# A change to a kernel

A Trainium2 kernel in raw Bass. Each change is traced through the code before it is run; then its result is given, and at the end why.

## The kernel

This version passes the check below. Parts that the changes do not touch are left out, as marked.

~~~python
from contextlib import ExitStack
import concourse.bass as bass
from concourse import mybir
ALU = mybir.AluOpType
ACT = mybir.ActivationFunctionType
AX = mybir.AxisListType
F32 = mybir.dt.float32
F16 = mybir.dt.float16
I32 = mybir.dt.int32
U32 = mybir.dt.uint32
P = 128
SLOTS = 32
# ... lines 13 to 24 left out
NORM_BESIDE, SCALE_BESIDE = 2, 3
DIAG_BESIDE = {3: (6,), 5: (7,)}
BOUND_BESIDE, FIT_BESIDE = 4, 5
DOWN_ORDER = (3, 2, 0, 1)
MIXED_BEFORE = 2
MIX_BESIDE = (1, 2, 3, 4, 5, 6, 7, 8, 9, 10, 11, 12, 12, 13)
SUMS_AT = (4, 8, 12, 15)
ROWS_AT = (17, 19, 21, 23)
# ... lines 33 to 38 stand in the diff
def down_turns(p):
    return [p - UNITS_BESIDE] if UNITS_BESIDE <= p < UNITS_BESIDE + 16 else []
def down_evicts(p):
# ... lines 42 to 47 stand in the diff
    BATCH, SEQ = x.shape
    DH = gamma.shape[0]
    H = D // DH
    INTER = w_up.shape[0]
    DC = D // P
    FT = INTER // P
    T = 512
    NB = BATCH * SEQ // T
    QUADS = H // 4
    GROUPS = 2 * INTER // 512
    UNITS = GROUPS * DC
    D_UNITS = FT
    PARAMS = 8 * 16
    assert VOCAB == P and SEQ == 256 and D == 512 and DH == 32 and FT == 16 and T == 2 * SEQ
    x_rows = x.rearrange("(n s) t -> n (s t)", s=2)
    x_cols = x.rearrange("(n s) (c p) -> n p (s c)", s=2, p=P)
    out_rows = out.rearrange("(n s) (c p) d -> n (s c) p d", s=2, p=P)
    def rows(v, n):
        return v.rearrange("(a n) -> a n", a=1).broadcast_to([P, n])
    def in_rows(v):
        return v.rearrange("(c p) -> c p", p=P)
    ctx = ExitStack()
    with ctx:
        def sb(name, shape, dt=F32):
            return ctx.enter_context(nc.sbuf_tensor(name, shape, dt))
# ... lines 73 to 78 stand in the diff
        val = sb("val", [P, 2, H, DH + 1], F16)
        wo_t = sb("wo_t", [P, 2, DC, D], F16)
        c16 = sb("c16", [P, 640], F16)
        ident16, cum0, cum1 = c16[:, 0:128], c16[:, 128:384], c16[:, 384:512]
        iota_row = c16[:, 512:640]
        hada16 = sb("hada16", [P, P], F16)
        su_b = sb("su_b", [P, D])
        ccol = sb("ccol", [P, 3])
        eps_col, iota_col = ccol[:, 0:2], ccol[:, 2:3]
        hid = sb("hid", [P, 2, FT, T], F16)
        xT = sb("xT", [P, 2, DC, T], F16)
        h1 = sb("h1", [P, 2, 4, D])
        oT = sb("oT", [P, QUADS, 2, T], F16)
        prod = sb("prod", [P, 2, T])
# ... lines 93 to 102 stand in the diff
        sg = sb("sg", [P, T])
        x16 = sg[:, :].bitcast(F16).rearrange("p (l d) -> p l d", l=2)
        a32 = sb("a32", [P, T])
        h_row = sb("h_row", [P, D])
        o_out = [a32, a32, a32, h_row]
        o16 = h_row[:, :].bitcast(F16).rearrange("p (l d) -> p l d", l=2)
        zr = sb("zr", [P, 4, 4])
        bn = sb("bn", [P, 6])
        mv = sb("mv", [P, 2])
        ve = sb("ve", [P, 4])
        rstd = sb("rstd", [P, 4])
        mhalf = sb("mhalf", [P, 64])
        pc = sb("pc", [P, 52])
        su_d, ws_u, ws_g, ws_d = pc[:, 0:FT], pc[:, FT:2 * FT], pc[:, 2 * FT:3 * FT], pc[:, 3 * FT:3 * FT + DC]
        sc = sb("sc", [P, 2 * FT])
        kap = sb("kap", [P, FT])
        vn = sb("vn", [P, 16])
        gl = sb("gl", [P, 16])
# ... lines 121 to 123 left out
        HID = [words(hid[:, i // 2, 8 * (i % 2):8 * (i % 2) + 8, :].rearrange("p a b -> p (a b)")) for i in range(4)]
        GU = [words(wgu[:, n, :, :, :].rearrange("p a b c -> p (a b c)")) for n in range(GROUPS)]
        WD = [words(wd[:, i, :, :, :, :].rearrange("p q a b c -> p (q a b c)")) for i in range(DC)]
        OT, XT = [words(t[:, :, :, :].rearrange("p a b c -> p (a b c)")) for t in (oT, xT)]
        P16 = words(p16[:, :, :, :].rearrange("p a b c -> p (a b c)"))
# ... lines 129 to 136 left out
        raw = [v.rearrange("p (k i d) -> p k i d", k=DC, d=P) for v in GU]
        gb, stat = cnt[:, 0:64], cnt[:, 64:192]
# ... lines 139 to 147 left out
        banks = [ctx.enter_context(nc.psum_tensor(f"bank{i}", [P, 512], F32)) for i in range(8)]
        GATE, UP = banks[0:2], banks[2:4]
        Y = banks[0:4]
        PICK = banks[4:6]
        COUNT = banks[7]
        HEADS = [banks[6 + i][:, 0:8 * (DH + 1)].rearrange("p (i d) -> p i d", d=DH + 1) for i in range(2)]
        WOUT = banks[6:8]
# ... lines 155 to 158 left out
        VT, PROJ, QKV, QK_TURN, SCORE = banks[6], banks[7], [banks[7], banks[6], banks[1]], banks[4:6], banks[4:8]
        names = """c_land e_land nw_land p_land w_land0 w_land1 w_land2 w_land3 par_land h_stored
        gu_land0 gu_land1 gu_land2 gu_land3 gu_land4 gu_land5 gu_land6 gu_land7 d_land0 d_land1 d_land2 d_land3
        ids_land idc_land hrow_land stored
        dve_step pool_step
        emb_ss emb_n t_ready t_copied vt_ready vt_copied proj_ready tok_ready x1_ready qk_ready v_ready
        prm_ready prm_copied hada16_ready
        feat_ready score_ready a_sq a_hi a_lo v_hi v_lo wo_hi wo_lo wo_scale wo_sum
        wv_sq wv_ss wv_diag wo_sq pow_asked pow_given qk_turned qk_copied
# ... lines 168 to 173 stand in the diff
        xc_done xhada_ready xThi_done xT_done
        gate_ready up_ready silu_done a_done ah_done al_done y_ready y_done y_last_done""".split()
        S = {n: sem(n) for n in names}
        def column(n):
            return 4 * (n // 2) + FT * (n % 2)
        def pair_columns(v, g):
            return v[:, :].rearrange("p (w c) -> p w c", w=2)[:, :, 4 * g:4 * g + 4]
# ... lines 181 to 183 left out
        def _(sp):
# ... lines 185 to 192 left out
            def gu_load(n):
                w, g = (w_up if n % 2 else w_gate), n // 2
                for i in range(4):
                    rows_of_tile = w[512 * g + P * i:512 * g + P * i + P, :].rearrange("p (k d) -> p k d", k=DC)
                    nc.sync.dma_start(raw[n][:, :, i, :], rows_of_tile).then_inc(S[f"gu_land{n}"], 16)
# ... lines 198 to 201 left out
            nc.sync.dma_start(ids_b[:, :], x_rows[0:1, :].broadcast_to([P, T])).then_inc(S["ids_land"], 16)
            nc.sync.dma_start(ids_c[:, :], x_cols[0, :, :]).then_inc(S["idc_land"], 16)
            small_load(2)
            gu_load(0)
            gu_load(1)
            small_load(3)
            down_load(3)
            for n in range(2, GROUPS):
                gu_load(n)
            down_load(2)
            sp.wait_ge(S["qk_ready"], 1)
# ... lines 213 to 222 stand in the diff
                nc.sync.dma_start(ids_c[:, :], x_cols[n, :, :]).then_inc(S["idc_land"], 16)
            def o_turn(n, q):
                if n and q == 0:
                    sp.wait_ge(S["wo_ready"], 4 * n)
                sp.wait_ge(S["ol_done"], QUADS * n + q + 1)
                nc.sync.dma_start_transpose(oT[:, q, :, :].rearrange("p l (m t) -> p (l m) t", t=P),
                                            o16.rearrange("p l d -> p (l d)")).then_inc(S["oT_done"], 16)
            def x_turn(n, m):
                sp.wait_ge(S["xl_done"], 4 * n + m + 1)
                if n or m:
                    sp.wait_ge(S["xhada_ready"], 4 * n + m)
                nc.sync.dma_start_transpose(xn16.rearrange("p (k t) -> p k t", t=P),
                                            x16.rearrange("p l d -> p (l d)")).then_inc(S["xc_done"], 16)
# ... lines 236 to 247 stand in the diff
                    if m < 3:
                        sp.wait_ge(S["y_done"], 3 * b + m + 1)
                    else:
                        sp.wait_ge(S["y_last_done"], b + 1)
                    nc.sync.dma_start(out_rows[b, m, :, :], o_out[m][:, :])\
# ... lines 253 to 262 stand in the diff
                block_io(b, b + 2 if b + 2 < NB else None, b + 1 if b + 1 < NB else None)
            sp.wait_ge(S["stored"], 16 * 4 * NB)
            sp.wait_ge(S["h_stored"], 16)
        @block.gpsimd
        def _(pool):
            steps = [0]
            def link(ins):
# ... lines 270 to 286 left out
            power(vn[:, 4:8], vn[:, 0:4]).then_inc(S["wv_diag"], 1)
            for i in range(2):
                pool.wait_ge(S["pow_asked"], 4 + i)
                power(stat[:, 96 + 16 * i:112 + 16 * i], stat[:, 64 + 16 * i:80 + 16 * i]).then_inc(S["pow_given"], 1)
            pair_power(0)
            pool.wait_ge(S["wo_scale"], 2)
            power(red[:, 3:4], red[:, 2:3]).then_inc(S["wo_scale"], 1)
# ... lines 294 to 301 stand in the diff
                pool.wait_ge(S["h_stored"], 16)
                pool.wait_ge(S["idc_land"], 16)
                pool.wait_ge(S["score_ready"], 1)
                for m in range(4):
                    nc.gpsimd.indirect_dma_start(h1[:, 0, m, :], None, h_table,
                                                 bass.IndirectOffsetOnAxis(ids_c[:, m:m + 1].bitcast(U32), axis=0))\
                        .then_inc(S["hrow_land"], 16)
            first_rows()
            def attend(n, s):
                if s in SUMS_AT:
                    q = SUMS_AT.index(s)
                    pool.wait_ge(S["oh_done"], QUADS * n + q + 1)
                    nc.gpsimd.tensor_tensor(o16[:, 1, :], wide[:, :], o16[:, 0, :], ALU.subtract)\
                        .then_inc(S["ol_done"], 1)
                if s in ROWS_AT and not first(n):
                    m = ROWS_AT.index(s)
                    pool.wait_ge(S["h_stored"], 16)
                    pool.wait_ge(S["wo_ready"], 4 * n + 1)
                    pool.wait_ge(S["h1_done"], 4 * n + m)
                    nc.gpsimd.indirect_dma_start(h_row[:, :], None, h_table,
                                                 bass.IndirectOffsetOnAxis(ids_c[:, m:m + 1].bitcast(U32), axis=0))\
                        .then_inc(S["hrow_land"], 16)
                if s in WO_AT:
                    m = WO_AT.index(s)
                    pool.wait_ge(S["ve_done"], 4 * n + m + 1)
                    power(rstd[:, m:m + 1], ve[:, m:m + 1]).then_inc(S["rstd_done"], 1)
            def feed(b, s):
                if s < FT:
                    pool.wait_ge(S["ah_done"], FT * b + s + 1)
                    nc.gpsimd.tensor_tensor(hid[:, 1, s, :], a32[:, :], hid[:, 0, s, :], ALU.subtract)\
# ... lines 332 to 337 stand in the diff
                if s == BOUND_AT + 2:
                    bound_power(0)
            def pair(b, s):
                if s:
                    product(b + 1, s)
# ... lines 343 to 352 stand in the diff
                if s == BOUND_BESIDE + 1:
# ... lines 354 to 360 stand in the diff
                feed(NB - 1, s)
        @block.vector
        def _(dve):
            steps = [0]
            def link(ins):
                steps[0] += 1
                ins.then_inc(S["dve_step"], 1)
                dve.wait_ge(S["dve_step"], steps[0])
            def power_of_two(dst, src):
                return nc.vector.tensor_scalar(dst.bitcast(U32), src.bitcast(U32), EXPONENT, None, ALU.bitwise_and)
            def butterfly(t, v):
                nc.vector.tensor_tensor(t[:, :, 0, :], v[:, :, 0, :], v[:, :, 1, :], ALU.add)
                return nc.vector.tensor_tensor(t[:, :, 1, :], v[:, :, 0, :], v[:, :, 1, :], ALU.subtract)
# ... lines 374 to 383 left out
            def group_diag(n):
# ... lines 385 to 387 left out
                elif n == 1:
                    dve.wait_ge(S["t_ready"], 16)
                nc.vector.tensor_tensor(gu_diags[n], ident.rearrange("p (a b) -> p a b", a=1).broadcast_to([P, 4, P]),
                                        rn[:, c].rearrange("p (a b) -> p a b", b=1).broadcast_to([P, 4, P]), ALU.mult)\
                    .then_inc(S["gu_diag"], 1)
            def unit(u, bank):
                dve.wait_ge(S["w_hi"], u + 1)
                nc.vector.tensor_tensor(wgu[:, u // 4, u % 4, 1, :], bank[:, :], wgu[:, u // 4, u % 4, 0, :],
                                        ALU.subtract).then_inc(S["w_lo"], 1)
            def down_mix(k):
# ... lines 398 to 402 left out
                elif k > MIXED_BEFORE and k % 4 == 0:
# ... lines 404 to 407 left out
                link(nc.vector.tensor_tensor(v[:, :, 1, :], v[:, :, 0, :], v[:, :, 1, :], ALU.subtract))
                nc.vector.scalar_tensor_tensor(v[:, :, 0, :], v[:, :, 0, :], 2.0, v[:, :, 1, :], ALU.mult, ALU.subtract)\
                    .then_inc(S["d_mix"], 1)
            def down_unit(v):
# ... lines 412 to 414 left out
                nc.vector.scalar_tensor_tensor(w[:, 1, :], D_HADA[:, :], s_w[:, half:half + 1], w[:, 0, :],
                                               ALU.mult, ALU.subtract).then_inc(S["d_lo"], 1)
# ... lines 417 to 420 left out
            def half_terms(i):
                c, cu = slice(8 * i, 8 * i + 8), slice(FT + 8 * i, FT + 8 * i + 8)
# ... lines 423 to 432 left out
            def half_scale(i):
                dve.wait_ge(S["bound_pow"], i + 1)
                c, cu = slice(8 * i, 8 * i + 8), slice(FT + 8 * i, FT + 8 * i + 8)
# ... lines 436 to 450 left out
                link(nc.vector.tensor_scalar(s_w, s_w, 2.0 ** 9, None, ALU.mult))
                link(nc.vector.tensor_tensor(gl[:, 12:13], gl[:, 12:13], gl[:, 8:9], ALU.mult))
                link(nc.vector.reciprocal(gl[:, 15:16], gl[:, 12:13]))
                nc.vector.tensor_scalar(k_d, gl[:, 15:16], 2.0 ** -24 / INTER ** 0.5, None, ALU.mult).then_inc(S["bound_done"], 1)
            def down_scale():
                dve.wait_ge(S["turned"], UNITS)
                for i in range(4):
# ... lines 458 to 474 stand in the diff
            link(nc.vector.memset(ones, 1.0))
            nc.vector.memset(val[:, 0, :, DH:DH + 1], 1.0)
            nc.vector.memset(val[:, 1, :, DH:DH + 1], 0.0).then_inc(S["v_lo"], 1)
            dve.wait_ge(S["emb_ss"], 1)
            nc.vector.tensor_scalar(stat[:, 0:1], stat[:, 10:11], 1.0 / D, 1e-6, ALU.mult, ALU.add).then_inc(S["pow_asked"], 1)
            dve.wait_ge(S["nw_land"], 16)
            dve.wait_ge(S["pow_given"], 1)
# ... lines 482 to 485 left out
            nc.vector.tensor_scalar(stat[:, 2:3], stat[:, 11:12], 1.0 / D, 1e-6, ALU.mult, ALU.add).then_inc(S["pow_asked"], 1)
# ... lines 487 to 491 left out
            nc.vector.tensor_scalar(stat[:, 4:5], mv[:, 1:2], 1e-5, None, ALU.add).then_inc(S["pow_asked"], 1)
            dve.wait_ge(S["pow_given"], 3)
            nc.vector.tensor_scalar(x1, h_tok, mv[:, 0:1], stat[:, 5:6], ALU.subtract, ALU.mult).then_inc(S["x1_ready"], 1)
# ... lines 495 to 498 left out
            def heads(v, n=H):
                return v.rearrange("p (h d) -> p h d", d=DH)
            def wide_row(v):
                return v.rearrange("p (a d) -> p a d", a=1).broadcast_to([P, H, DH])
            def per_head(v):
                return v.rearrange("p (h a) -> p h a", a=1).broadcast_to([P, H, DH])
            def features(i):
# ... lines 506 to 509 left out
                link(nc.vector.tensor_tensor(heads(b), heads(a), wide_row(gb[:, 32:64]), ALU.add))
                link(nc.vector.reduce_sum(mean, heads(b), AX.X))
                link(nc.vector.tensor_scalar(mean, mean, 1.0 / DH, None, ALU.mult))
                link(nc.vector.tensor_tensor(heads(a), heads(b), per_head(mean), ALU.subtract))
                link(nc.vector.tensor_tensor(b, a, a, ALU.mult))
                link(nc.vector.reduce_sum(var, heads(b), AX.X))
                nc.vector.tensor_scalar(var, var, 1.0 / DH, 1e-5, ALU.mult, ALU.add).then_inc(S["pow_asked"], 1)
# ... lines 517 to 526 left out
            for rt in range(DC):
                last = nc.vector.tensor_scalar(v_diag[:, rt, :], ident, vn[:, 4 + rt:5 + rt], None, ALU.mult)
            last.then_inc(S["wv_diag"], 1)
# ... lines 530 to 538 left out
            att_v = att[:, :, :, :].rearrange("p l (q j) v -> p l j q v", j=4)
            for j in range(4):
                dve.wait_ge(S["a_hi"], j + 1)
                nc.vector.scalar_tensor_tensor(att_v[:, 1, j, :, :], sq[:, j, :].rearrange("p (q v) -> p q v", v=P), 32.0,
                                               att_v[:, 0, j, :, :], ALU.mult, ALU.subtract).then_inc(S["a_lo"], 1)
            dve.wait_ge(S["v_hi"], 1)
            nc.vector.scalar_tensor_tensor(val[:, 1, :, 0:DH], heads(QKV[2][:, :]), V_TOP, val[:, 0, :, 0:DH],
                                           ALU.mult, ALU.subtract).then_inc(S["v_lo"], 1)
# ... lines 547 to 552 left out
                link(power_of_two(gl[:, 2:3], red[:, 3:4]))
                link(nc.vector.tensor_scalar(vn[:, 0:4], vn[:, 8:12], gl[:, 2:3], 2.0 ** 15, ALU.mult, ALU.mult))
                link(nc.vector.reciprocal(gl[:, 4:5], gl[:, 2:3]))
                nc.vector.tensor_scalar(k_o, gl[:, 4:5], 2.0 ** -15 / V_TOP, None, ALU.mult).then_inc(S["wo_scale"], 1)
            def wo_low(k):
                dve.wait_ge(S["wo_hi"], k + 1)
                nc.vector.scalar_tensor_tensor(wo_t[:, 1, k, :], TURN_SMALL[16 + k][:, :], vn[:, k:k + 1], wo_t[:, 0, k, :],
                                               ALU.mult, ALU.subtract).then_inc(S["wo_lo"], 1)
# ... lines 561 to 573 stand in the diff
                    dve.wait_ge(S["heads_ready"], i + 1)
                    for k in range(2):
                        z = HEADS[k][:, :, DH:DH + 1].rearrange("p (m h) a -> p m (h a)", m=2)
                        last = nc.vector.tensor_tensor(zr[:, 2 * k:2 * k + 2, :], z,
                                                       eps_col.rearrange("p (m a) -> p m a", a=1).broadcast_to([P, 2, 4]),
                                                       ALU.add)
                    last.then_inc(S["den_done"], 1)
# ... lines 581 to 584 left out
                    for k in range(2):
                        last = nc.vector.tensor_tensor(
                            wide[:, 256 * k:256 * k + 256].rearrange("p (i d) -> p i d", d=DH), HEADS[k][:, :, 0:DH],
                            zr[:, 2 * k:2 * k + 2, :].rearrange("p m (h a) -> p (m h) a", a=1).broadcast_to([P, 8, DH]),
                            ALU.mult)
                    last.then_inc(S["o_done"], 1)
                if s in X_LOW_AT:
                    m = X_LOW_AT.index(s)
                    i = 4 * n + m
                    dve.wait_ge(S["xh_done"], i + 1)
                    nc.vector.scalar_tensor_tensor(x16[:, 1, :], wide[:, :], rstd[:, m:m + 1], x16[:, 0, :],
                                                   ALU.mult, ALU.subtract).then_inc(S["xl_done"], 1)
                if s in X_MIX_AT:
                    m = X_MIX_AT.index(s)
# ... lines 599 to 601 left out
                    nc.vector.tensor_tensor(xT[:, 1, :, c], PICK[1][:, :].rearrange("p (k t) -> p k t", t=P), xT[:, 0, :, c],
                                            ALU.subtract).then_inc(S["xT_done"], 1)
                if s in WO_AT:
                    m = WO_AT.index(s)
                    i = 4 * n + m
                    dve.wait_ge(S["wo_ready"], i + 1)
                    dve.wait_ge(S["hrow_land"], 64 if isinstance(n, int) and n == 0 else 16 * (i + 1))
                    row = h1[:, n % 2, m, :] if isinstance(n, int) else h1[:, bass.ds(n % 2, 1), m, :].rearrange("p a d -> p (a d)")
                    resid = row if isinstance(n, int) and n == 0 else h_row[:, :]
                    nc.vector.scalar_tensor_tensor(row, WOUT[m % 2][:, :], k_o, resid, ALU.mult, ALU.add)\
# ... lines 612 to 619 left out
                    nc.vector.tensor_scalar(ve[:, m:m + 1], mv[:, 1:2], 1e-5, None, ALU.add).then_inc(S["ve_done"], 1)
                    dve.wait_ge(S["xl_done"], i)
                    dve.wait_ge(S["ol_done"], QUADS * n + QUADS)
                    nc.vector.scalar_tensor_tensor(wide[:, :], row, mv[:, 0:1], su_b[:, :], ALU.subtract, ALU.mult)\
# ... lines 624 to 628 left out
            def feed(b, s, bank):
                if s < FT:
                    i = FT * b + s
# ... lines 632 to 637 left out
            def finish(b, m):
                i = 4 * b + m
                dve.wait_ge(S["y_ready"], i + 1)
                if m:
                    dve.wait_ge(S["stored"], 16 * i)
                nc.vector.scalar_tensor_tensor(o_out[m][:, :], Y[m][:, :], k_d,
                                               h1[:, bass.ds(b % 2, 1), m, :].rearrange("p a d -> p (a d)"),
                                               ALU.mult, ALU.add).then_inc(S["y_done" if m < 3 else "y_last_done"], 1)
# ... lines 646 to 711 left out
            with dve.Fori(1, NB - 1) as b:
# ... lines 713 to 724 left out
            for s in range(SLOTS):
                feed(NB - 1, s, UP[s % 2])
            for m in range(4):
                finish(NB - 1, m)
        @block.scalar
        def _(act):
            squares = {}
            def square_sum(dst, src, name, unused=sg[:, :], **kw):
                if squares:
                    act.wait_ge(S[squares["last"]], squares[squares["last"]])
                squares[name] = squares.get(name, 0) + 1
                squares["last"] = name
                out = unused if len(src.shape) == 2 else unused.rearrange("p (k d) -> p k d", d=src.shape[2])
                nc.scalar.activation(out, src, ACT.Square, accum_out=dst, **kw).then_inc(S[name], 1)
            def copy(dst, src, **kw):
                return nc.scalar.activation(dst, src, ACT.Copy, **kw)
            def gu_square(n, i):
# ... lines 742 to 745 left out
                square_sum(ss[:, column(n) + i:column(n) + i + 1], raw[n][:, :, i, :], "gu_ss",
# ... lines 747 to 755 left out
            def unit(u, bank):
                act.wait_ge(S["turned"], u + 1)
                copy(wgu[:, u // 4, u % 4, 0, :], bank[:, :]).then_inc(S["w_hi"], 1)
# ... lines 759 to 765 left out
            def small_copy(u):
                act.wait_ge(S["t_ready"], u + 1)
                copy(small_t[u // 4][:, u % 4, :], TURN_SMALL[u][:, :]).then_inc(S["t_copied"], 1)
            act.wait_ge(S["vt_ready"], 1)
            copy(xTf, VT[:, :]).then_inc(S["vt_copied"], 1)
# ... lines 771 to 777 left out
            nc.scalar.dma_start(h_table, h_tok).then_inc(S["h_stored"], 16)
            act.wait_ge(S["vt_ready"], 2)
            copy(xTf, VT[:, :]).then_inc(S["vt_copied"], 1)
# ... lines 781 to 788 left out
            def qk_copy(i):
                act.wait_ge(S["qk_turned"], i + 1)
                copy(qkT[:, 512 * i:512 * i + 512], QK_TURN[i][:, :]).then_inc(S["qk_copied"], 1)
# ... lines 792 to 799 left out
            act.wait_ge(S["h_stored"], 16)
            act.wait_ge(S["score_ready"], 1)
            att_v = att[:, :, :, :].rearrange("p l (q j) v -> p l j q v", j=4)
            for j in range(4):
                nc.scalar.activation(sq[:, j, :], SCORE[j][:, :], ACT.Square).then_inc(S["a_sq"], 1)
                act.wait_ge(S["a_sq"], j + 1)
                copy(att_v[:, 0, j, :, :], sq[:, j, :].rearrange("p (q v) -> p q v", v=P), scale=32.0).then_inc(S["a_hi"], 1)
            act.wait_ge(S["v_ready"], 1)
            copy(val[:, 0, :, 0:DH], QKV[2][:, :].rearrange("p (h d) -> p h d", d=DH), scale=V_TOP).then_inc(S["v_hi"], 1)
            def wo_high(k):
                if k == 0:
                    act.wait_ge(S["wo_scale"], 4)
                act.wait_ge(S["t_ready"], 17 + k)
                copy(wo_t[:, 0, k, :], TURN_SMALL[16 + k][:, :], scale=vn[:, k:k + 1]).then_inc(S["wo_hi"], 1)
            def product(n, s):
                if s == 0:
                    act.wait_ge(S["count_ready"], n + 1)
                    act.wait_ge(S["p_done"], H * n)
                    copy(cnt[:, :], COUNT[:, :]).then_inc(S["count_copied"], 1)
# ... lines 819 to 827 stand in the diff
                    act.wait_ge(S["o_done"], QUADS * n + q + 1)
                    if not (isinstance(n, int) and n == 0 and q == 0):
                        act.wait_ge(S["oT_done"], 16 * (QUADS * n + q))
                    copy(o16[:, 0, :], wide[:, :]).then_inc(S["oh_done"], 1)
                if s in X_MIX_AT:
                    m = X_MIX_AT.index(s)
                    act.wait_ge(S["xhada_ready"], 4 * n + m + 1)
                    if m == 0:
                        act.wait_ge(S["up_ready"], FT * n)
                    copy(xT[:, 0, :, m * P:(m + 1) * P], PICK[1][:, :].rearrange("p (k t) -> p k t", t=P))\
                        .then_inc(S["xThi_done"], 1)
            def x_high(n, s):
                if s - 1 in WO_AT:
                    m = WO_AT.index(s - 1)
                    act.wait_ge(S["xm_done"], 4 * n + m + 1)
                    act.wait_ge(S["rstd_done"], 4 * n + m + 1)
                    if not (isinstance(n, int) and n == 0 and m == 0):
                        act.wait_ge(S["xc_done"], 16 * (4 * n + m))
                    copy(x16[:, 0, :], wide[:, :], scale=rstd[:, m:m + 1]).then_inc(S["xh_done"], 1)
            def down_copy(v):
# ... lines 848 to 850 left out
                copy(wt[:, v % 2, :], D_TURN[:, :]).then_inc(S["d_copied"], 1)
            def down_unit(v):
# ... lines 853 to 855 left out
                half = v % 4 // 2
                copy(wd[:, DOWN_ORDER[v // 4], v % 4, 0, :, :].rearrange("p f d -> p (f d)"), D_HADA[:, :],
                     scale=s_w[:, half:half + 1]).then_inc(S["d_hi"], 1)
            def feed(b, s, bank, between=()):
                if s < FT:
                    i = FT * b + s
                    act.wait_ge(S["gate_ready"], i + 1)
# ... lines 863 to 868 stand in the diff
                x_high(0, s)
                product(0, s)
                if s < 2:
                    wo_high(2 * s)
                    wo_high(2 * s + 1)
                for u in units_of_slot(s):
                    unit(u, TURN[u % 4])
# ... lines 876 to 884 left out
            for s in range(SLOTS):
# ... lines 886 to 907 left out
                elif s < 6:
                    down_square(2 + (s - 2) // 2, 2 * (s % 2))
                    down_square(2 + (s - 2) // 2, 2 * (s % 2) + 1)
            act.wait_ge(S["y_ready"], 4)
            act.wait_ge(S["stored"], 64)
            with act.Fori(1, NB - 1) as b:
# ... lines 914 to 922 left out
                act.wait_ge(S["y_ready"], 4 * b + 4)
                act.wait_ge(S["stored"], 64 * b + 64)
            for s in range(SLOTS):
                feed(NB - 1, s, GATE[s % 2])
                feed_high(NB - 1, s)
        @block.tensor
        def _(pe):
            mm = nc.tensor.matmul
            def turn(bank, pieces, rights, done):
                for i in range(4):
                    if rights is None:
                        last = nc.tensor.transpose(bank[:, i * P:(i + 1) * P], pieces(i), ident)
                    else:
                        last = mm(bank[:, i * P:(i + 1) * P], pieces(i), rights(i), start=True, stop=True)
                last.then_inc(done, 1)
            def split_mm(dst, w, v, first, final):
                mm(dst, w[0], v[0], start=first, stop=False)
                mm(dst, w[0], v[1], start=False, stop=False)
                return mm(dst, w[1], v[0], start=False, stop=final)
            def turn_unit(u, bank):
# ... lines 943 to 945 left out
                turn(bank, lambda i: raw[n][:, k, i, :], lambda i: gu_diags[n][:, i, :], S["turned"])
# ... lines 947 to 955 left out
            def bound_sum(i):
                pe.wait_ge(S["bound_asked"], i + 1)
                mm(SUMS[:, i:i + 1], ones, st4[:, 8 + i:9 + i], start=True, stop=True).then_inc(S["bound_sum"], 1)
# ... lines 959 to 968 left out
            def down_hada(v):
# ... lines 970 to 974 left out
                mm(D_HADA[:, :], hada, wt[:, v % 2, :], start=True, stop=True).then_inc(S["d_hada"], 1)
# ... lines 976 to 1000 left out
            for k in range(DC):
                last = mm(PROJ[:, :], xTf[:, k * P:(k + 1) * P], small_t[0][:, k, :], start=(k == 0), stop=(k == DC - 1))
            last.then_inc(S["proj_ready"], 1)
# ... lines 1004 to 1010 left out
            for i in range(2):
                pe.wait_ge(S["t_copied"], 8 + 4 * i)
                for k in range(DC):
                    last = mm(QKV[i][:, :], xTf[:, k * P:(k + 1) * P], small_t[1 + i][:, k, :],
                              start=(k == 0), stop=(k == DC - 1))
                last.then_inc(S["qk_ready"], 1)
# ... lines 1017 to 1026 left out
            for q in range(QUADS):
                for j in range(4):
                    r = slice(DH * j, DH * j + DH)
                    last = mm(SCORE[j][:, q * P:(q + 1) * P], qkT[r, q * P:(q + 1) * P],
                              qkT[r, 512 + q * P:512 + (q + 1) * P], start=True, stop=True)
            last.then_inc(S["score_ready"], 1)
            small_unit(15)
            pe.wait_ge(S["t_copied"], 16)
            for k in range(DC):
                last = mm(QKV[2][:, :], xTf[:, k * P:(k + 1) * P], small_t[3][:, k, :], start=(k == 0), stop=(k == DC - 1))
            last.then_inc(S["v_ready"], 1)
            pe.wait_ge(S["prm_copied"], 1)
# ... lines 1039 to 1044 stand in the diff
                    if isinstance(n, int) and n == 0:
# ... lines 1046 to 1063 stand in the diff
                    q = SUMS_AT.index(s)
                    pe.wait_ge(S["pl_done"], H * n + 4 * q + 4)
                    if not (isinstance(n, int) and n == 0 and q == 0):
                        pe.wait_ge(S["o_done"], QUADS * n + q)
                    if q == 0:
                        pe.wait_ge(S["count_copied"], n + 1)
                    for m in range(4):
                        for j in range(4):
# ... lines 1072 to 1078 stand in the diff
                    m = X_MIX_AT.index(s)
                    pe.wait_ge(S["xc_done"], 16 * (4 * n + m + 1))
                    pe.wait_ge(S["xT_done"], 4 * n + m)
                    if isinstance(n, int) and n == 0 and m == 0:
                        pe.wait_ge(S["hada16_ready"], 1)
                    mm(PICK[1][:, :], hada16[:, :], xn16[:, 0:512], start=True, stop=False)
                    mm(PICK[1][:, :], hada16[:, :], xn16[:, 512:1024], start=False, stop=True).then_inc(S["xhada_ready"], 1)
                if s in WO_AT:
                    m = WO_AT.index(s)
                    if m == 0:
                        pe.wait_ge(S["oT_done"], 16 * (QUADS * n + QUADS))
# ... lines 1090 to 1093 left out
                    for k in range(DC):
                        last = split_mm(WOUT[m % 2][:, :], [oT[:, k, i, c] for i in range(2)],
                                        [wo_t[:, i, k, :] for i in range(2)], k == 0, k == DC - 1)
                    last.then_inc(S["wo_ready"], 1)
            def feed_half(s, half, bank, done):
                n = 2 * (s // 4) + half
                c = slice(P * (s % 4), P * (s % 4) + P)
                for k in range(DC):
                    last = split_mm(bank[:, :], [wgu[:, n, k, l, c] for l in range(2)],
                                    [xT[:, l, k, :] for l in range(2)], k == 0, k == DC - 1)
                last.then_inc(done, 1)
            def feed_down(b, s):
                m, part = (s - FT) // 4, (s - FT) % 4
                if m == 0:
                    pe.wait_ge(S["al_done"], FT * b + 4 * part + 4)
                    if part == 0:
                        pe.wait_ge(S["silu_done"], FT * b + FT - 1)
                        pe.wait_ge(S["a_done"], FT * b + FT - 1)
                if m == 1 and part == 0:
                    pe.wait_ge(S["a_done"], FT * b + FT)
                c = slice(m * P, m * P + P)
                for f in range(4 * part, 4 * part + 4):
                    last = split_mm(Y[m][:, :].rearrange("p (a d) -> p a d", d=P), [hid[:, l, f, c] for l in range(2)],
                                    [wd[:, :, f // 4, l, f % 4, :] for l in range(2)], f == 0, f == FT - 1)
                if part == 3:
                    last.then_inc(S["y_ready"], 1)
            def feed(b, s):
                if s < FT:
                    i = FT * b + s
                    if s == 0:
                        pe.wait_ge(S["xT_done"], 4 * b + 4)
                    if s == 1 and isinstance(b, int):
# ... lines 1126 to 1149 left out
            for s in range(SLOTS):
                if s < FT:
                    if s == 0:
                        pe.wait_ge(S["xT_done"], 4)
# ... lines 1154 to 1179 left out
                else:
                    if s == FT:
                        down_hada(15)
                    if s < FT + 4:
                        pe.wait_ge(S["d_lo"], 13 + s - FT)
# ... lines 1185 to 1187 left out
            with pe.Fori(1, NB - 1) as b:
# ... lines 1189 to 1192 left out
            for s in range(SLOTS):
                feed(NB - 1, s)
# ... lines 1195 to 1197 left out
def constants(seq):
# ... lines 1199 to 1206 left out
    half = np.concatenate([ident, causal[:P], causal[P:, P:], np.tile(np.arange(P), (P, 1))], axis=1)
    column = np.concatenate([(1e-5 * A_TOP * weight).reshape(-1, P).T, np.arange(P)[:, None]], axis=1)
    return {"c_square": np.concatenate([ident, hada], axis=1), "c_half": half.astype(np.float16),
            "c_column": column.astype(np.float32)}
def kernel(**inputs):
# ... lines 1212 to 1219 left out
    for name, a in given.items():
        arrays[f"in_{name}"] = a
        args.append(nc.dram_tensor(f"in_{name}", a.shape, mybir.dt.from_np(a.dtype), kind="ExternalInput").ap())
    shape = (batch, seq, given["L0_tok_emb_table"].shape[1])
    out = nc.dram_tensor("out", shape, F32, kind="ExternalOutput").ap()
    tower(nc, *args, out)
    return run_bass_kernel_spmd(nc, [arrays], core_ids=[0]).results[0]["out"]
~~~

## The check

Each version is built for the chip and then run in the instruction-level simulator with its race detector on. The run must end, and the outputs must be finite and agree with the reference within bounds. A version can fail by a data race, a semaphore race, a deadlock, NaN or inf, wrong values, a read of memory that it has not written, or a refusal by the build. The simulator fills memory that was never written with NaN and refuses most reads of bytes that still belong to an earlier tile.

## Change 1, to the kernel above

~~~diff
--- before.py
+++ after.py
@@ -33,6 +33,7 @@
 WO_AT = (18, 20, 22, 24)
 X_LOW_AT = (20, 22, 24, 26)
 X_MIX_AT = (23, 25, 27, 29)
+NEXT_AT = (12, 14, 18, 25)
 def units_of_slot(s):
     first = sum(UNITS_IN_SLOT[:s])
     return list(range(first, first + UNITS_IN_SLOT[s]))
@@ -42,6 +43,12 @@
     return [p - UNITS_BESIDE - 1] if UNITS_BESIDE < p <= UNITS_BESIDE + 16 else []
 def units_beside(p):
     return [BEFORE + p] if p < UNITS_BESIDE else []
+def fetched(n, q, m):
+    if q == 0:
+        return 0, 10 * (n - 1) + m
+    if m % 2 == 0:
+        return 0, 10 * (n - 1) + 4 + 2 * (q - 1) + m // 2
+    return 1, 6 * (n - 1) + 2 * (q - 1) + m // 2
 def tower(nc, x, emb, norm_w, proj_w, wq, wk, wv, wo, gamma, beta, su_ug, su_dp, wsc_ug, wsc_dp,
           w_up, w_gate, w_down, c_square, c_half, c_column, out):
     VOCAB, D = emb.shape
@@ -73,6 +80,7 @@
         def sem(name):
             return ctx.enter_context(nc.semaphore(name))
         h_table = nc.dram_tensor("h_table", [VOCAB, D], F32, kind="Internal").ap()
+        att_tables = [nc.dram_tensor(f"att_table{q}", [VOCAB, 8 * P], F16, kind="Internal").ap() for q in range(QUADS)]
         wgu = sb("wgu", [P, GROUPS, DC, 2, 512], F16)
         wd = sb("wd", [P, DC, FT // 4, 2, 4, P], F16)
         att = sb("att", [P, 2, H, P], F16)
@@ -93,10 +101,15 @@
         x_mid = prod[:, 0, :]
         xn16 = prod[:, 1, :].bitcast(F16)
         p16 = sb("p16", [P, 2, 4, T], F16)
-        onehot = p16[:, 1, 3, :].rearrange("p (c v) -> p c v", c=4)
+        onehot0 = p16[:, 1, 3, :].rearrange("p (c v) -> p c v", c=4)
         cnt = sb("cnt", [P, T])
         onehotT = sb("onehotT", [P, T], F16)
+        onehot = onehotT[:, :].rearrange("p (c v) -> p c v", c=4)
+        p_even = att[:, :, :, :].rearrange("p l h v -> p (l h v)").rearrange("p (l j t) -> p l j t", l=2, j=4)
+        PB = [p_even, p16]
         ids_b = sb("ids_b", [P, T], I32)
+        stages = [ids_b[:, :].bitcast(F16), hid[:, 0, FT - 2:FT, :].rearrange("p a b -> p (a b)")]
+        ids_p = sb("ids_p", [P, 4], I32)
         ids_c = sb("ids_c", [P, 4], I32)
         ids_f = sb("ids_f", [P, 4])
         wide = sb("wide", [P, D])
@@ -168,6 +181,7 @@
         gu_ss gu_rn gu_pow gu_diag turned w_hi w_lo
         d_ss d_mix d_diag sc_ready bound_asked bound_sum bound_low bound_pow bound_done
         d_turned d_copied d_hada d_hi d_lo
+        tab_stored idp_land pg_land0 pg_land1 pt_land0 pt_land1 ps_done
         onehotT_ready onehot_ready count_ready count_copied picked p_done ph_done pl_done
         heads_ready den_done rden_done o_done oh_done ol_done oT_done
         wo_ready h1_done bn_done mv_done ve_done rstd_done xs_done xa_done xm_done xh_done xl_done
@@ -213,10 +227,24 @@
             down_load(0)
             sp.wait_ge(S["qk_ready"], 2)
             down_load(1)
-            def load_ids_rows(n):
+            def store_tables():
+                sp.wait_ge(S["a_lo"], 4)
+                for q in range(QUADS):
+                    nc.sync.dma_start(att_tables[q].rearrange("t (l h v) -> t l h v", l=2, v=P),
+                                      att[:, :, 4 * q:4 * q + 4, :]).then_inc(S["tab_stored"], 16)
+            def load_gather_ids(n):
                 sp.wait_ge(S["c_land"], 16)
-                sp.wait_ge(S["onehotT_ready"], n)
-                nc.sync.dma_start(ids_b[:, :], x_rows[n:n + 1, :].broadcast_to([P, T])).then_inc(S["ids_land"], 16)
+                nc.sync.dma_start(ids_p[:, :], x_cols[n, :, :]).then_inc(S["idp_land"], 16)
+            def p_turn(n, q, m):
+                way, g = fetched(n, q, m)
+                sp.wait_ge(S[f"pg_land{way}"], 16 * g + 16)
+                if n == 1 and q == 0 and m == 0:
+                    sp.wait_ge(S["tab_stored"], 64)
+                    sp.wait_ge(S["picked"], H)
+                if m == 0 and (n, q) != (1, 0):
+                    sp.wait_ge(S["heads_ready"], QUADS * n + q - 1)
+                nc.sync.dma_start_transpose(PB[q % 2][:, :, :, m * P:(m + 1) * P].rearrange("p l j t -> p (l j) t"),
+                                            stages[way]).then_inc(S[f"pt_land{way}"], 16)
             def load_ids_columns(n):
                 sp.wait_ge(S["c_land"], 16)
                 sp.wait_ge(S["hrow_land"], 64 * n)
@@ -236,12 +264,21 @@
             def block_io(b, n, turning):
                 for q in range(QUADS):
                     if turning is not None:
+                        if q == 3 and turning < NB - 1:
+                            load_gather_ids(turning + 1)
+                        for m in range(4):
+                            if q < 3:
+                                p_turn(turning, q + 1, m)
+                            elif turning < NB - 1 and m < 2:
+                                p_turn(turning + 1, 0, m)
                         o_turn(turning, q)
+                if turning is not None and turning < NB - 1:
+                    p_turn(turning + 1, 0, 2)
                 if turning is not None:
                     x_turn(turning, 0)
                 for m in range(4):
-                    if n is not None and m == 2:
-                        load_ids_rows(n)
+                    if m == 3 and turning is not None and turning < NB - 1:
+                        p_turn(turning + 1, 0, 3)
                     if n is not None and m == 3:
                         load_ids_columns(n)
                     sp.wait_ge(S["c_land"], 16)
@@ -253,10 +290,17 @@
                         .then_inc(S["stored"], 16)
                     if turning is not None and m < 3:
                         x_turn(turning, m + 1)
-            load_ids_rows(1)
+            load_gather_ids(1)
+            store_tables()
             for q in range(QUADS):
+                if q == 3:
+                    for m in range(2):
+                        p_turn(1, 0, m)
                 o_turn(0, q)
+            p_turn(1, 0, 2)
             for m in range(4):
+                if m == 3:
+                    p_turn(1, 0, 3)
                 x_turn(0, m)
             load_ids_columns(1)
             for b in range(NB):
@@ -294,8 +338,29 @@
             def product(n, h):
                 if h < H:
                     pool.wait_ge(S["ph_done"], H * n + h + 1)
-                    nc.gpsimd.tensor_tensor(p16[:, 1, h % 4, :], prod[:, h % 2, :], p16[:, 0, h % 4, :], ALU.subtract)\
+                    p = p16 if first(n) else PB[h // 4 % 2]
+                    nc.gpsimd.tensor_tensor(p[:, 1, h % 4, :], prod[:, h % 2, :], p[:, 0, h % 4, :], ALU.subtract)\
                         .then_inc(S["pl_done"], 1)
+            def gather(n, q, m):
+                way, g = fetched(n, q, m)
+                pool.wait_ge(S["h_stored"], 16)
+                pool.wait_ge(S["idp_land"], 16 * n)
+                if first(n - 1) and q == 0:
+                    if m == 0:
+                        pool.wait_ge(S["tab_stored"], 64)
+                        pool.wait_ge(S["onehotT_ready"], 1)
+                if way == 1 and q == 1 and m == 1 and not first(n - 1):
+                    pool.wait_ge(S["y_ready"], 4 * n - 4)
+                if not (first(n - 1) and m == way and q == way):
+                    pool.wait_ge(S[f"pt_land{way}"], 16 * g)
+                nc.gpsimd.indirect_dma_start(stages[way], None, att_tables[q],
+                                             bass.IndirectOffsetOnAxis(ids_p[:, m:m + 1].bitcast(U32), axis=0))\
+                    .then_inc(S[f"pg_land{way}"], 16)
+            def fetch(n, s):
+                if s < H - 4:
+                    gather(n, s // 4 + 1, s % 4)
+                elif s in NEXT_AT and not (isinstance(n, int) and n == NB - 1):
+                    gather(n + 1, 0, NEXT_AT.index(s))
             def first(n):
                 return isinstance(n, int) and n == 0
             def first_rows():
@@ -332,6 +397,8 @@
                         .then_inc(S["al_done"], 1)
             for s in range(SLOTS):
                 product(0, s)
+                if s in NEXT_AT:
+                    gather(1, 0, NEXT_AT.index(s))
                 attend(0, s)
                 if s in NORM_AT:
                     pair_power(NORM_AT[s])
@@ -343,10 +410,12 @@
                 feed(b, s)
                 if s == 0:
                     product(b + 1, s)
+                fetch(b + 1, s)
                 attend(b + 1, s)
             for s in range(SLOTS):
                 feed(0, s)
                 product(1, s)
+                fetch(1, s)
                 attend(1, s)
                 if s == NORM_BESIDE:
                     pair_power(3)
@@ -354,7 +423,7 @@
                     bound_power(1)
                 if s == FIT_BESIDE + 1:
                     bound_power(2)
-            with pool.Fori(1, NB - 1) as b:
+            for b in range(1, NB - 1):
                 for s in range(SLOTS):
                     pair(b, s)
             for s in range(SLOTS):
@@ -458,17 +527,20 @@
                     last = nc.vector.tensor_scalar(d_diag[:, i, :], ident, ws_d[:, i:i + 1], None, ALU.mult)
                 last.then_inc(S["d_diag"], 1)
             def ids(n):
-                dve.wait_ge(S["ids_land"], 16 * (n + 1))
-                dve.wait_ge(S["picked"], H * n)
-                nc.vector.tensor_scalar(onehotT[:, :], ids_b[:, :], iota_col, None, ALU.is_equal)\
-                    .then_inc(S["onehotT_ready"], 1)
+                zero = isinstance(n, int) and n == 0
+                if zero:
+                    dve.wait_ge(S["ids_land"], 16)
+                    nc.vector.tensor_scalar(onehotT[:, :], ids_b[:, :], iota_col, None, ALU.is_equal)\
+                        .then_inc(S["onehotT_ready"], 1)
+                else:
+                    dve.wait_ge(S["picked"], H)
+                    dve.wait_ge(S["count_ready"], n)
                 dve.wait_ge(S["idc_land"], 16 * (n + 1))
                 dve.wait_ge(S["onehot_ready"], 2 * n)
                 nc.vector.tensor_copy(ids_f[:, :], ids_c[:, :]).then_inc(S["onehot_ready"], 1)
                 dve.wait_ge(S["onehot_ready"], 2 * n + 1)
-                dve.wait_ge(S["heads_ready"], QUADS * n)
                 for c in range(4):
-                    last = nc.vector.tensor_scalar(onehot[:, c, :], iota_row, ids_f[:, c:c + 1], None, ALU.is_equal)
+                    last = nc.vector.tensor_scalar((onehot0 if zero else onehot)[:, c, :], iota_row, ids_f[:, c:c + 1], None, ALU.is_equal)
                 last.then_inc(S["onehot_ready"], 1)
             dve.wait_ge(S["c_land"], 16)
             nc.vector.tensor_copy(hada16[:, :], hada).then_inc(S["hada16_ready"], 1)
@@ -561,13 +633,29 @@
             def product(n, s):
                 if s < H:
                     i = H * n + s
-                    dve.wait_ge(S["picked"], i + 1)
-                    if s == 0:
-                        dve.wait_ge(S["count_copied"], n + 1)
-                    if not (isinstance(n, int) and i < 2):
+                    if isinstance(n, int) and n == 0:
+                        dve.wait_ge(S["picked"], i + 1)
+                        if s == 0:
+                            dve.wait_ge(S["count_copied"], n + 1)
+                        if i >= 2:
+                            dve.wait_ge(S["pl_done"], i - 1)
+                        nc.vector.tensor_tensor(prod[:, s % 2, :], PICK[s % 2][:, :], cnt[:, :], ALU.mult)\
+                            .then_inc(S["p_done"], 1)
+                    else:
+                        raw = PB[s // 4 % 2]
+                        if s % 4 == 0:
+                            for way in range(2 if s else 1):
+                                dve.wait_ge(S[f"pt_land{way}"], 16 * fetched(n, s // 4, 2 + way if s else 3)[1] + 16)
+                        if s == 1:
+                            dve.wait_ge(S["xhada_ready"], 4 * n)
                         dve.wait_ge(S["pl_done"], i - 1)
-                    nc.vector.tensor_tensor(prod[:, s % 2, :], PICK[s % 2][:, :], cnt[:, :], ALU.mult)\
-                        .then_inc(S["p_done"], 1)
+                        nc.vector.tensor_tensor(prod[:, s % 2, :], raw[:, 0, s % 4, :], raw[:, 1, s % 4, :], ALU.add)\
+                            .then_inc(S["ps_done"], 1)
+                        if s == 0:
+                            dve.wait_ge(S["count_copied"], n + 1)
+                        dve.wait_ge(S["ps_done"], i - H + 1)
+                        nc.vector.tensor_tensor(prod[:, s % 2, :], prod[:, s % 2, :], cnt[:, :], ALU.mult)\
+                            .then_inc(S["p_done"], 1)
             def attend(n, s):
                 if s in SUMS_AT:
                     i = QUADS * n + SUMS_AT.index(s)
@@ -819,9 +907,10 @@
                 if s < H:
                     i = H * n + s
                     act.wait_ge(S["p_done"], i + 1)
-                    if s % 4 == 0:
-                        act.wait_ge(S["heads_ready"], QUADS * n + s // 4)
-                    copy(p16[:, 0, s % 4, :], prod[:, s % 2, :]).then_inc(S["ph_done"], 1)
+                    zero = isinstance(n, int) and n == 0
+                    if zero and s % 4 == 0:
+                        act.wait_ge(S["heads_ready"], s // 4)
+                    copy((p16 if zero else PB[s // 4 % 2])[:, 0, s % 4, :], prod[:, s % 2, :]).then_inc(S["ph_done"], 1)
             def attend(n, s):
                 if s in SUMS_AT:
                     q = SUMS_AT.index(s)
@@ -863,6 +952,8 @@
                     nc.scalar.activation(sg[:, :], bank[:, :], ACT.Silu, scale=sc[:, s:s + 1]).then_inc(S["silu_done"], 1)
             def feed_high(b, s):
                 if s < FT:
+                    if s == FT - 2 and not (isinstance(b, int) and b == NB - 1):
+                        act.wait_ge(S["pt_land1"], 96 * (b + 1))
                     act.wait_ge(S["a_done"], FT * b + s + 1)
                     copy(hid[:, 0, s, :], a32[:, :]).then_inc(S["ah_done"], 1)
             for s in range(SLOTS):
@@ -1039,6 +1130,8 @@
             pe.wait_ge(S["wo_scale"], 1)
             mm(SUMS[:, 0:2], ones, st4[:, 4:6], start=True, stop=True).then_inc(S["wo_sum"], 1)
             def attend(n, s):
+                zero = isinstance(n, int) and n == 0
+                tokens = onehot0 if zero else onehot
                 if s == 0:
                     pe.wait_ge(S["onehot_ready"], 2 * n + 2)
                     pe.wait_ge(S["h1_done"], 4 * n)
@@ -1046,18 +1139,15 @@
                         pe.wait_ge(S["a_sq"], 4)
                     for i in range(2):
                         c = SEQ * i
-                        mm(COUNT[:, c:c + SEQ], onehot[:, 2 * i, :], cum0, start=True, stop=False)
-                        last = mm(COUNT[:, c + P:c + SEQ], onehot[:, 2 * i + 1, :], cum1, start=False, stop=True)
+                        mm(COUNT[:, c:c + SEQ], tokens[:, 2 * i, :], cum0, start=True, stop=False)
+                        last = mm(COUNT[:, c + P:c + SEQ], tokens[:, 2 * i + 1, :], cum1, start=False, stop=True)
                     last.then_inc(S["count_ready"], 1)
-                for h in (0, 1) if s == 0 else (s + 1,) if s + 1 < H else ():
-                    i = H * n + h
+                for h in () if not zero else (0, 1) if s == 0 else (s + 1,) if s + 1 < H else ():
                     if h == 0:
-                        pe.wait_ge(S["onehotT_ready"], n + 1)
+                        pe.wait_ge(S["onehotT_ready"], 1)
                         pe.wait_ge(S["a_lo"], 4)
-                    if h < 2:
-                        pe.wait_ge(S["xT_done"], 4 * n)
-                    if not (isinstance(n, int) and i < 2):
-                        pe.wait_ge(S["p_done"], i - 1)
+                    if h >= 2:
+                        pe.wait_ge(S["p_done"], h - 1)
                     mm(PICK[h % 2][:, :], att[:, 0, h, :], onehotT[:, :], start=True, stop=False)
                     mm(PICK[h % 2][:, :], att[:, 1, h, :], onehotT[:, :], start=False, stop=True).then_inc(S["picked"], 1)
                 if s in SUMS_AT:
@@ -1072,7 +1162,7 @@
                             for w, p in ((0, 0), (1, 0), (0, 1)):
                                 first = m % 2 == 0 and j == 0 and w == 0 and p == 0
                                 final = m % 2 == 1 and j == 3 and p == 1
-                                last = mm(HEADS[m // 2][:, 4 * (m % 2) + j, :], p16[:, p, j, m * P:(m + 1) * P],
+                                last = mm(HEADS[m // 2][:, 4 * (m % 2) + j, :], (p16 if zero else PB[q % 2])[:, p, j, m * P:(m + 1) * P],
                                           val[:, w, 4 * q + j, :], start=first, stop=final, skip_group_check=True)
                     last.then_inc(S["heads_ready"], 1)
                 if s in X_MIX_AT:
~~~

### Trace

1. The hunks in order.
- `NEXT_AT`, `fetched`: slot list; map (n, q, m) to a stage and a running count.
- `att_tables`: four DRAM tables [128, 1024] F16.
- Views: `onehot0` in `p16`, `onehot` on `onehotT`, `p_even` on `att`, `stages` on `ids_b` and `hid[:, 0, 14:16]`; new `ids_p`.
- Seven new semaphores.
- SP: `load_ids_rows` goes; `store_tables`, `load_gather_ids`, `p_turn` come, placed in `block_io` and the prologue.
- Pool: `product` on `PB`; `gather`, `fetch`; loop unrolled.
- DVE: `ids` and `product` split on n = 0.
- ACT: `product` on `PB`; `feed_high` waits `pt_land1`.
- PE: picks for block 0 only; `COUNT` and `HEADS` operands follow.

2. Shapes, with H = 16, QUADS = 4. `att` holds 2·16·128 = 4096 halves, `p_even` 2·4·512 = 4096. Each stage is 1024 halves, one table row. The transpose target is [128, 8, 128]; `(l j)` merges since l steps 2048 = 4·512. It is F16, in SBUF, on SP, offsets of 256 bytes. All transposes stay on one stream. The new SBUF tensor `ids_p` holds 16 bytes a partition. Semaphores rise by seven against the 256 on the core, of which some are reserved; the value of NB is not printed.

3. Counts of `fetched`. Way 0, n = 1: q = 0 gives 0..3; q = 1, 2, 3 with m = 0, 2 give 4,5 / 6,7 / 8,9; n = 2 starts at 10. Way 1: 0,1 / 2,3 / 4,5; n = 2 starts at 6. Pool issues slots 0..11 for q = 1..3, then 12, 14, 18, 25 for the next q = 0, so g rises by one per way. ACT's 96·(b+1) is 6·16 per block, which agrees.

4. Can several increments meet one wait? Gather g waits `pt_land{way}` ≥ 16g, transpose g waits `pg_land{way}` ≥ 16g+16. One DMA per semaphore is in flight, so each count names one transfer. `tab_stored` is only waited at its full 64. The skipped wait covers (1,0,0) and (1,1,1), both g = 0. The chain also orders every reuse of a stage.

5. `ids_p` overwrite. `load_gather_ids(turning + 1)` sits at q == 3, after `p_turn(turning, 3, 2)` and `(turning, 3, 3)` were issued at q == 2. Those waited on `pg_land` for the last gathers of block `turning`, and step 4 covers the earlier ones. Pool's wait `idp_land` ≥ 16·turning precedes those gathers, so the increments are ordered too. The read of the new ids waits 16n.

6. Stage 0 is `ids_b`. Its only other reader is the `onehotT` compare of block 0; gather (1,0,0) waits `onehotT_ready` ≥ 1. Closed by that line.

7. Stage 1 is `hid[:, 0, 14:16]`. Who reads it when gather (n,1,1) lands? The down matmuls of block n−2, all finished at `y_ready` = 4(n−2)+4 = 4n−4, the value waited. Pool's `feed` reads of it precede `al_done`, which PE waits in `feed_down`. For n = 1 the bytes are the setup view `HID[1]`; Pool has by then passed `feed(0, 0)`, which waits for ACT's first write into `hid`, but the users of `HID` are left out. ACT's later writes at s = 14, 15 follow `pt_land1` ≥ 96(b+1), the completion of the last way-1 transpose. For b = NB−1 no gather follows.

8. Writes into `PB`. `p_turn(1,0,0)` overwrites `att` after `tab_stored` 64 and `picked` 16, which cover the table stores and PE's picks. For other (n, q) the wait is `heads_ready` ≥ 4n+q−1: (1,1) waits 4, all of block 0 on `p16`; (1,2) waits 5, quad (1,0) on `p_even`; (2,0) waits 7, quad (1,2); each is the quad two back, the last user of that buffer. Heads of that quad waited `pl_done`, which follows ACT's and DVE's accesses. `onehot0` was read by earlier PE matmuls; the Trainium skill, "TensorE: Matmul & The Clock Gate", states that matmuls complete in program order.

9. DVE reads of `PB`. At s = 0, n = 1: `fetched(1,0,3)` gives wait 64 on way 0, all four pieces. At s = 4: way 0 m = 2, g = 5, wait 96; way 1 m = 3, g = 1, wait 32. Earlier pieces are complete by step 4. ACT overwrites plane 0 after `p_done`, Pool plane 1 after `ph_done`, both after the add. This makes the removed ACT `heads_ready` wait redundant through step 8. `ps_done` ≥ i−15: i = 16 gives 1, the add just issued.

10. `prod`. `pl_done` ≥ i−1 covers head i−2 in the same half. `prod[:, 1]` is `xn16`, read by PE up to `xhada_ready` = 4n; for n ≥ 1 DVE's removed `picked` wait is replaced at s == 1. `prod[:, 0]` is `x_mid`: its users are left out; its DVE uses lead to `xm_done` in block n−1, and DVE passes `xh_done` in `X_LOW_AT` slot 26 before s = 0. `cnt` is read after `count_copied` ≥ n+1.

11. `onehot` on `onehotT`. DVE writes after `picked` ≥ 16 and `count_ready` ≥ n, covering both PE readers. PE reads after `onehot_ready` ≥ 2n+2. The dropped `heads_ready` wait guarded `p16`, which `ids` no longer writes for n ≥ 1. The position of `ids(1)` on DVE is left out; it formerly waited `picked` 16 at the same place.

12. Does SP block itself? Order for turning = n: `p_turn(n,1,0..3)`, `o_turn(n,0)`. Pool gathers (n,1,m) at slots 0..3; DVE slot 4 needs them; `ol_done` comes at Pool slot 4. Pool slot 4 runs gather (n,2,0) first, waiting for transpose (n,1,2), already issued. Slot 5's gather waits for (n,1,3). `p_turn(n,2,0)` follows `o_turn(n,0)`, needing Pool's slot 4 only; (n,2,2) needs slot 6, whose `product` depends on quad 1. `oh_done` for q = 1 needs `oT_done` of q = 0, issued earlier. No cycle.

13. Next-block pieces. SP: (n+1,0,0), (n+1,0,1), `o_turn(n,3)`, (n+1,0,2), `x_turn(n,0)`. Pool slot 12 gathers after ids loaded behind `o_turn(n,2)` (Pool slot 12 `attend`, q = 2). This is a suspicion: `fetch` precedes `attend` in slot 12. Gather (n+1,0,0) waits `idp_land` ≥ 16(n+1). SP issues that load at q == 3, after `o_turn(n,2)` at q == 2, which waits `ol_done` ≥ 4n+3. `SUMS_AT` = (4, 8, 12, 15), so q = 2 is slot 12, and Pool raises `ol_done` to 4n+3 in `attend(n, 12)`, after `fetch(n, 12)`.

14. With numbers. Block 0: `load_gather_ids(1)` is issued early, so gather (1,0,0) at slot 12 passes; `p_turn(1,0,0)` follows `o_turn(0,2)` without a cycle. Block 1: Pool runs `feed(0,12)`, `product(1,12)`, `fetch(1,12)` → `gather(2,0,0)`, waiting `idp_land` ≥ 32. The value is 16. SP, in `block_io(0, 2, 1)`, stands at `o_turn(1,2)` waiting `ol_done` ≥ 7; the value is 6, and only Pool's `attend(1,12)` raises it. `load_gather_ids(2)` lies behind that wait. The gather exists when NB > 2, which the printed loops from 1 to NB−1 indicate.

15. Build risk. `fetched(n, ...)` with a loop value on DVE uses only integer q and m in its branches; the arithmetic on n resembles `16 * (4 * n + m)`. No printed operand breaks a stated rule.

16. Weighing. Steps 4 to 11 close the races on printed lines. The cycle of step 14 holds on every schedule: Pool waits for `idp_land` 32, SP waits for `ol_done` 7. An unseen setup race or refusal could come first but is not shown. The forecast is a deadlock at slot 12 of block 1.

Verdict before the run: it deadlocks (chance of passing: 3 in 100).

### Result

The version deadlocked.

~~~text
DeadlockException: Deadlock detected!
simulate(): machine quiescent with 12 timeline(s) still parked — deadlock:
  Core 0: PL waits for SP, SP waits for PL.
  The program has branches, so an instruction said to be still to come may never run.
  Core 0: PL is stuck at I-906 (EventSemaphore, just before kernel.py:356): idp_land (Sem183) is 16 and must be >= 32. SP I-174 (DMACopy, kernel.py:237) would add 16, but comes 1 instruction after I-172, where SP is stuck; 5 more instructions would add to it.
  Core 0: SP is stuck at I-172 (DmaTransposeAnt, kernel.py:256): ol_done (Sem202) is 6 and must be >= 7. PL I-911 (TensorTensor, kernel.py:379) would add 1, but comes 3 instructions after I-906, where PL is stuck; 25 more instructions would add to it.
  Core 0: ACT is stuck at I-4186 (Activation, kernel.py:828): a_done (Sem222) is 14 and must be >= 15. DVE I-2934 (TensorScalarPtr, k
~~~

## Trying a fix

Step 14 found it: PL waits for `idp_land` 32 at 16, SP for `ol_done` 7 at 6. The message is cut in its ACT line. The load must precede `o_turn(turning, 2)` yet follow quad 3's `p_turn` calls, whose `pg_land` waits protect `ids_p`.

~~~diff
--- before.py
+++ after.py
@@ -265,6 +265,4 @@
                 for q in range(QUADS):
                     if turning is not None:
-                        if q == 3 and turning < NB - 1:
-                            load_gather_ids(turning + 1)
                         for m in range(4):
                             if q < 3:
@@ -272,4 +270,6 @@
                             elif turning < NB - 1 and m < 2:
                                 p_turn(turning + 1, 0, m)
+                        if q == 2 and turning < NB - 1:
+                            load_gather_ids(turning + 1)
                         o_turn(turning, q)
                 if turning is not None and turning < NB - 1:
~~~

The load now needs only Pool's gathers of slots 8 to 11 and transposes ordered behind slot 8, so Pool's slot 12 can pass. The last `pg_land` waits on both ways still precede the overwrite of `ids_p`, and no count changes. The remaining risk is a race or wait first reached in later blocks, such as the reuse of `hid` or `x_mid`, whose users are partly left out. A pass is the likelier result. Chance of passing: 76 in 100.

The patched version passed the check.

The run confirms that the patch cures the fault for the simulator; the patched version was not run on a chip. It gives up no part of the change and adds no wait. The cause's "The load must precede `o_turn(turning, 2)`" is too strong: by the printed code, `fetch` behind `attend` on Pool would also open this cycle, which no run tested. The forecast's open points on `hid` and `x_mid` rested on left-out lines.

## Why change 1 failed

The deciding rule comes from the code: each engine's `wait_ge` blocks what stands behind it in its stream. The `o_turn` wait also stands in the passing kernel, where no Pool wait on a later SP transfer preceded the subtract that raises `ol_done`.

A chip would hang as well (not run): the cycle is in program order and holds on every schedule, and the Trainium skill, "Debugging Trainium Hangs", lists unsatisfiable semaphore waits as a cause of hangs.

The trace in hindsight. The forecast of the trace was right. Steps 13 and 14 decided it, and they hold.

Step 5 checked the `ids_p` overwrite for a race only; the same placement's cycle surfaced in step 13. Step 12's "No cycle" covers quads 1 and 2 only.

Steps 7 (`HID[1]` users), 10 (`x_mid` users) and 11 (position of `ids(1)`) rested on left-out lines, and step 14 (NB > 2) on what the printed loops indicate; step 15 rested on resemblance to existing arithmetic. The first run settles that the build accepts the kernel and that NB > 2. The patched version keeps the lines of steps 7, 10 and 11 and passed, so the simulator raised no race there. The trace named no second fault, and the run of the patched version showed none.

To carry over. When a change adds a prefetch whose consumer waits on a DMA issued from another engine's stream, list the waits that stand before that DMA on the issuing engine and check that none needs an increment placed after the consumer's wait. Run this for the first steady block, since the prologue may issue the load early and hide the cycle.
